# A change to a kernel

A Trainium2 kernel in raw Bass. Each change is traced through the code before it is run; then its result is given, and at the end why.

## The inputs

From the reference program:

~~~python
kernel_name = 'mk_conv_attn_hybrid_d4_conv_nchw128_r4_25f6aa'
~~~

The reference program's inputs, by name, type and shape:

~~~text
x: float32 [16, 32, 16, 16]
L0_conv_w_theta: float32 [4, 32]
L0_conv_w_phi: float32 [4, 32]
L0_conv_w_g: float32 [16, 32]
L0_conv_w_o: float32 [32, 16]
L0_conv_gamma: float32 [1]
L1_conv_gamma: float32 [32]
L1_conv_beta: float32 [32]
L1_conv_W_in: float32 [128, 32]
L1_conv_conv_w: float32 [64, 1, 4]
L1_conv_conv_b: float32 [64]
L1_conv_W_x: float32 [34, 64]
L1_conv_W_dt: float32 [64, 2]
L1_conv_b_dt: float32 [64]
L1_conv_A_log: float32 [64, 16]
L1_conv_D_skip: float32 [64]
L1_conv_W_out: float32 [32, 64]
L1_conv_W_p: float32 [32, 32]
L1_conv_b_p: float32 [32]
L1_conv_s1: float32 [1]
L1_conv_s2: float32 [1]
L2_attn_Wq: float32 [256, 32]
L2_attn_Wk: float32 [256, 32]
L2_attn_Wv: float32 [256, 32]
L2_attn_Wu: float32 [32, 256]
L2_attn_bu: float32 [32]
L2_ffn_router_w: float32 [32, 8]
L2_ffn_router_b: float32 [8]
L2_ffn_expert_w: float32 [8, 32, 32]
L2_ffn_expert_b: float32 [8, 32]
L3_attn_edge_index: int32 [2, 1048576]
L3_attn_edge_values: float32 [1048576]
L3_attn_positions: float32 [65536, 3]
L3_attn_qkv_w: float32 [32, 96]
L3_attn_qkv_b: float32 [96]
L3_attn_proj_w: float32 [32, 32]
L3_attn_proj_b: float32 [32]
L3_attn_gate_w: float32 [4, 1]
L3_attn_gate_b: float32 [4]
L3_ffn_ffn_w1: float32 [33, 19, 32, 128]
L3_ffn_ffn_b1: float32 [33, 19, 128]
L3_ffn_ffn_w2: float32 [33, 19, 128, 32]
L3_ffn_ffn_b2: float32 [33, 19, 32]
L3_ffn_wq: float32 [33, 19, 32, 32]
L3_ffn_wk: float32 [33, 19, 32, 32]
L3_ffn_wv: float32 [33, 19, 32, 32]
L3_ffn_wo: float32 [33, 19, 32, 32]
L3_ffn_attn_mask: bool [33, 19]
L3_ffn_ffn_mask: bool [33, 19]
~~~

## The kernel

This version passes the check below. Parts that the changes do not touch are left out, as marked.

~~~python
from contextlib import ExitStack
from itertools import islice
import concourse.bass as bass
from concourse import mybir
ALU = mybir.AluOpType
ACT = mybir.ActivationFunctionType
F32 = mybir.dt.float32
BF16 = mybir.dt.bfloat16
I32 = mybir.dt.int32
U32 = mybir.dt.uint32
U8 = mybir.dt.uint8
AX_X = mybir.AxisListType.X
AX_XY = mybir.AxisListType.XY
P = 128
C = 32
G = P // C
J = 4
N = 256
NT = J * N
HALF = 512
B = G * J
def broadcast_rows(ap, rows):
    return bass.AP(ap.tensor, ap.offset, [[0, rows]] + [list(x) for x in ap.ap])
def hybrid_kernel(nc, a, out):
    with ExitStack() as ctx:
        def sb(name, shape, dt=F32):
            return ctx.enter_context(nc.sbuf_tensor(name, shape, dt))
        def sem(name):
            return ctx.enter_context(nc.semaphore(name))
        ps = ctx.enter_context(nc.psum_tensor("ps", [P, 8, HALF], F32))
        def bank(k, n=1):
            return ps[:, k:k + n, :].rearrange("p a b -> p (a b)")
# ... lines 33 to 41 left out
        X = sb("X", [P, NT])
        xn = sb("xn", [P, NT])
        sq = sb("sq", [P, NT])
        rstd = sb("rstd", [P, NT])
# ... lines 46 to 66 left out
        S = 16
        PARTS = 3
        BC = PARTS * 2 * S
        w_rows = sb("w_rows", [P, 2, 2, S])
        pick_state = sb("pick_state", [BC, S, 2, 64], BF16)
        skip_diag = sb("skip_diag", [P, P])
        late = sb("late", [P, 32 * P])
        parts = late[0:BC, 0:J * HALF].bitcast(BF16)
        wout_nat = sb("wout_nat", [P, C])
        wout_t = sb("wout_t", [P, C])
        wout_m = sb("wout_m", [P, 1])
        work = sb("work", [P, 23 * NT])
        def area(at, n):
            return work[:, at * NT:(at + n) * NT]
        theta = area(0, 1)
        pool_w = area(1, 1)
        phi_bd = area(2, 1).rearrange("p (j g m) -> p j g m", j=J, g=G)
        gp_bd = area(3, 1).rearrange("p (j g m) -> p j g m", j=J, g=G)
        small = pool_w[:, 0:2 * N].rearrange("p (k j m) -> p k j m", k=2, j=J)
        pixels = lambda t, h: t[:, h * NT:(h + 1) * NT]
        att = area(4, 2)
        att_t = area(6, 2)
        vb = area(8, 1)
        mx0 = sb("mx0", [P, 32])
        sm0 = sb("sm0", [P, 32])
        rs0 = sb("rs0", [P, 32])
        TAPS = 4
        taps_in = area(21, 1)[:, 0:64 * TAPS].rearrange("p (d k) -> p d k", k=TAPS)
        w_taps = area(21, 1)[:, 256:256 + 2 * TAPS * 64].rearrange("p (v k d) -> p v k d", v=2, k=TAPS)
        skip_1 = area(21, 1)[:, 768:768 + P]
        skip_2 = area(21, 1)[:, 896:896 + P]
        u_act = area(5, 4)
        z_act = area(9, 4)
        dt_act = area(13, 4)
        dtu = area(17, 4)
        c_part = [area(1 + k, 1).bitcast(BF16)[:, 0:NT] for k in range(PARTS)]
        minus = sb("minus", [P, P], BF16)
        x1 = sb("x1", [P, J, N + TAPS - 1])
        x2 = sb("x2", [P, J, N + TAPS - 1])
        dA = sb("dA", [P, 2, NT])
        dBu = sb("dBu", [P, 2, NT])
        hst = sb("hst", [P, 2, NT])
# ... lines 109 to 117 stand in the diff
        bn6 = sb("bn6", [P, J, 6])
        bn2 = sb("bn2", [P, J, 2])
        rs4 = sb("rs4", [P, J])
        H2 = 8
        WT = N // C
        wq2 = sb("wq2", [C, H2, C])
        wk2 = sb("wk2", [C, H2, C])
        wv2 = sb("wv2", [C, H2, C])
        wu_nat = sb("wu_nat", [C, H2 * C])
        wu_t = sb("wu_t", [C, H2 * C])
        w_km = sb("w_km", [P, H2, P])
        w_vu = sb("w_vu", [P, H2 * C])
        b_u = sb("b_u", [P, 1])
        band = sb("band", [P, 3, C])
        older, upto, after = band[:, 0, :], band[:, 1, :], band[:, 2, :]
        idle_bf = sb("idle_bf", [P, HALF], BF16)
        zero_bf = sb("zero_bf", [P, P], BF16)
        qm = area(0, 8).rearrange("p (t h q) -> p t h q", h=H2, q=C)
        s2_buf = [area(8 + k, 1) for k in range(3)]
        pt_buf = [area(11 + k, 1) for k in range(2)]
        lu_buf = [area(13 + 2 * k, 2).rearrange("p (g m w q) -> p g m w q", g=G, m=WT, w=2) for k in range(2)]
        vm_buf = [area(19 + k, 1) for k in range(4)]
        PAD = C + N
        xpad = work[:, 17 * NT:17 * NT + J * PAD].rearrange("p (j t) -> p j t", t=PAD)
        UNITS = 2 * J
        SEGS = G * WT
        mx2 = sb("mx2", [P, 2, SEGS])
        sm2 = sb("sm2", [P, 2, SEGS])
        E2 = 8
        r_bd = sb("r_bd", [P, G, E2])
        e_bd = x1[:, :, :].rearrange("p j t -> p (j t)")[:, 0:NT].rearrange("p (e g c) -> p e g c", g=G, c=C)
        rb_all = sb("rb_all", [P, G, E2])
        THIRD = 3 * G * E2
        eb_bd = x2[THIRD:P, 0, 0:P]
        gate_t = area(13, 1)[THIRD:P, :]
        gate_parts = area(13, 1)[0:THIRD, 0:HALF].bitcast(BF16)
        pick_expert = area(18, 1)[0:THIRD, N:N + HALF].bitcast(BF16).rearrange("p (e g c) -> p e g c", e=E2, c=C)
        split = area(17, 1)[:, 0:3 * N // 2].bitcast(BF16).rearrange("p (t k e) -> p t k e", k=3, e=G * E2)
        rank = sb("rank", [P, E2])
        TT = 2 * J
# ... lines 158 to 180 left out
        cand_i = hC[:, 0, 0:SEG].bitcast(U32)
        cand = hC[:, 1, 0:SEG]
        k_a = hC[:, 1, SEG:2 * SEG].bitcast(I32)
        k_b = hC[:, 1, 2 * SEG:3 * SEG].bitcast(I32)
        k_key = hC[:, 1, 3 * SEG:4 * SEG].bitcast(I32)
# ... lines 186 to 202 left out
        col_hot = hC[:, 0, 0:SLOTS * C // 2].bitcast(BF16).rearrange("p (s c) -> p s c", c=C)
# ... lines 204 to 210 left out
        g_x = hC[:, 0, SLOTS * C // 2:SLOTS * C // 2 + GW].bitcast(I32)
        g_u = hC[:, 0, SLOTS * C // 2 + GW:SLOTS * C // 2 + 2 * GW]
# ... lines 213 to 244 left out
        vm3 = [flat2(hst), flat2(hC)]
        SC = G * BL * KN
        k3 = work[:, 6 * NT:6 * NT + J * BL * KN].rearrange("p (s k) -> p s k", k=KN)
        s3 = [work[:, 6 * NT + (j + 1) * SC:6 * NT + (j + 2) * SC] for j in range(J)]
# ... lines 249 to 320 left out
        gathered = sem("gathered")
# ... lines 322 to 388 left out
        act_chain = sem("act_chain")
        bd0_ready = sem("bd0_ready")
        first_ps = sem("first_ps")
        FIRST_PS = dict(theta=1, phi=2, g=3, logits=4, values=6, turned=7, out=9)
        first_sb = sem("first_sb")
        FIRST_SB = dict(theta=1, phi=2, g=3, values=4, exp=5, turned=7)
        pooled = sem("pooled")
        POOLED = dict(phi=1, phi_half=2, g=3)
        shifted0 = sem("shifted0")
        prob0 = sem("prob0")
        norm_in = sem("norm_in")
        centred = sem("centred")
        squared = sem("squared")
        variance = sem("variance")
        rstd_sb = sem("rstd_sb")
        bn_sb = sem("bn_sb")
        rs4_sb = sem("rs4_sb")
        normed = sem("normed")
        w1_dve = sem("w1_dve")
        win_sb = sem("win_sb")
        wdt_ps = sem("wdt_ps")
        x1_sb = sem("x1_sb")
        x12 = sem("x12")
        x2_sb = sem("x2_sb")
        taps_sb = sem("taps_sb")
        xz_ps = sem("xz_ps")
        uz_sb = sem("uz_sb")
        UZ = dict(u=1, z=3)
        dt_ps = sem("dt_ps")
        dt_parts = sem("dt_parts")
        dt_log = sem("dt_log")
        dt_sb = sem("dt_sb")
        dt_later = sem("dt_later")
        dtu_sb = sem("dtu_sb")
        w_rows_sb = sem("w_rows_sb")
        b_rows_ps = sem("b_rows_ps")
        b_rows_sb = sem("b_rows_sb")
        b_out = sem("b_out")
        b_in = [sem(f"b_in{k}") for k in range(4)]
        part_ps = sem("part_ps")
# ... lines 429 to 434 stand in the diff
        dbu_done = sem("dbu_done")
        scan_done = sem("scan_done")
        hc_done = sem("hc_done")
        gated = sem("gated")
        wp_ps = sem("wp_ps")
        x_new = sem("x_new")
        stored = sem("stored")
        block = ctx.enter_context(nc.Block())
        def load_w0(names):
            for g in range(G):
                r = slice(C * g, C * g + C)
                for k, name, rows in names:
                    yield nat0[C * g:C * g + rows, k, r], a["L0_conv_w_" + name]
        QUERY_KEY, VALUE = ((0, "theta", 4), (1, "phi", 4)), ((2, "g", 16),)
        def load_wo():
            for g in range(G):
                r = slice(C * g, C * g + C)
                yield nat0[r, 3, r], a["L1_conv_W_p"]
                yield wo_nat[r, C * g:C * g + 16], a["L0_conv_w_o"]
            yield gamma0[:, :], broadcast_rows(a["L0_conv_gamma"], P)
        def load_w1():
            over = lambda n, v: bass.AP(v.tensor, v.offset, [[0, n]] + [list(x) for x in v.ap])
            split = lambda n, t: t
            col = lambda v: v.rearrange("(c o) -> c o", o=1)
            for dst, name in ((ln_g, "gamma"), (ln_b, "beta"), (b_p[:, :], "b_p")):
                yield split(G, dst), over(G, col(a["L1_conv_" + name]))
            for g in range(G):
                r = slice(C * g, C * g + C)
                yield win_nat[r, :, :], a["L1_conv_W_in"].rearrange("(r e) c -> e r c", e=C)
                k = g % 2
                yield wout_nat[r, :], a["L1_conv_W_out"][:, C * k:C * k + C]
            yield taps_in.rearrange("p d k -> p (d k)"), \
                broadcast_rows(a["L1_conv_conv_w"].rearrange("d o k -> (d o k)"), P)
            yield s1[:, :], broadcast_rows(a["L1_conv_s1"], P)
            yield s2[:, :], broadcast_rows(a["L1_conv_s2"], P)
            for dst, name in ((conv_b, "conv_b"), (b_dt, "b_dt"), (d_skip, "D_skip")):
                yield split(2, dst[:, :]), over(2, col(a["L1_conv_" + name]))
            yield split(2, a_log[:, :]), over(2, a["L1_conv_A_log"])
            for v in range(2):
                r = slice(64 * v, 64 * v + 64)
# ... lines 475 to 491 left out
        n_ex = 16 * len(list(load_experts()))
# ... lines 493 to 511 left out
        n_w3 = 16 * len(list(load_w3()))
        n_w2 = 16 * len(list(load_w2()))
        n_w0 = 16 * len(list(load_w0(QUERY_KEY + VALUE)))
        n_wo = 16 * len(list(load_wo()))
        n_w1 = 16 * len(list(load_w1()))
# ... lines 517 to 569 left out
        def _(sp):
# ... lines 571 to 595 left out
            for r in range(PARTS):
                sp.wait_ge(part_round, r + 1)
                for j in range(J):
                    sp.dma_start(parts[2 * S * r:2 * S * (r + 1), j * NT:(j + 1) * NT],
                                 c_part[r][2 * S * j:2 * S * (j + 1), :]).then_inc(c_in, 16)
            sp.wait_ge(b_out, 16)
            late_weights = load_w3()
            for i in range(J * S):
                j, n = i // S, i % S
# ... lines 605 to 608 left out
                for v in range(2):
                    sp.dma_start(b_buf[i % 4][64 * v:64 * v + 64, :],
                                 broadcast_rows(b_dram[j, S * v + n, :], 64)).then_inc(b_in[i % 4], 16)
# ... lines 612 to 655 left out
        def _(pool):
# ... lines 657 to 718 left out
            for k in range(2):
                for v in range(2):
                    nc.gpsimd.tensor_scalar(w_rows[:, k, v, :], wx_t[:, 2 + k * S:2 + (k + 1) * S],
# ... lines 722 to 726 left out
            nc.gpsimd.tensor_copy(pick_state[:, :, :, :],
                                  diag[0:BC, :].rearrange("p (v n) -> p n v", v=2).unsqueeze(3)
                                  .to_broadcast([BC, S, 2, 64])).then_inc(w_rows_sb, 1)
# ... lines 730 to 744 left out
                link(nc.gpsimd.affine_select(out=upto[r, :], in_=upto[r, :], compare_op=ALU.is_ge,
                                             fill=0.0, base=0, pattern=[[1, C]], channel_multiplier=-1))
                link(nc.gpsimd.affine_select(out=after[r, :], in_=after[r, :], compare_op=ALU.is_gt,
                                             fill=0.0, base=0, pattern=[[-1, C]], channel_multiplier=1))
            pool.wait_ge(bd0_ready, 2)
            for t in (w_q3, w_k3, w_p3):
                link(nc.gpsimd.memset(t[:, :], 0.0))
            link(nc.gpsimd.memset(w_v3, 0.0))
            link(nc.gpsimd.memset(head_scale[:, :], float(C // H3) ** -0.5))
            for g in range(G):
                r = slice(C * g, C * g + C)
                link(nc.gpsimd.affine_select(out=head_scale[r, :], in_=head_scale[r, :],
                                             compare_op=ALU.is_ge, fill=0.0, base=0,
                                             pattern=[[-8, H3]], channel_multiplier=1))
                link(nc.gpsimd.affine_select(out=head_scale[r, :], in_=head_scale[r, :],
                                             compare_op=ALU.is_ge, fill=0.0, base=7,
                                             pattern=[[8, H3]], channel_multiplier=-1))
            nc.gpsimd.memset(b_v3[:, :], 0.0).then_inc(filled, 1)
            pool.wait_ge(filled, FILLED["w3"])
            nc.gpsimd.iota(rank[:, :], pattern=[[-1, E2]], base=E2, channel_multiplier=0,
                           allow_small_or_imprecise_dtypes=True).then_inc(filled, 1)
            def gather(i, done=gathered):
                nc.gpsimd.indirect_dma_start(
                    out=hit[:, i // C, 0, i % C:i % C + 1], out_offset=None,
                    in_=a["L3_attn_edge_values"].rearrange("(e o) -> e o", o=1),
                    in_offset=bass.IndirectOffsetOnAxis(ap=tab_i[:, i:i + 1], axis=0)).then_inc(done, 16)
            def state_input(i):
                j, n = i // S, i % S
                if i == 0:
                    pool.wait_ge(dtu_sb, 1)
                    pool.wait_ge(hot_used, 2)
                    pool.wait_ge(rows_sb, SLOTS // CHUNK)
                pool.wait_ge(b_in[i % 4], 32 * (i // 4 + 1))
                if i >= 2:
                    pool.wait_ge(scan_done, i - 1)
                nc.gpsimd.tensor_tensor(dBu[:, i % 2, :], dtu[:, j * NT:(j + 1) * NT], b_buf[i % 4],
                                        ALU.mult).then_inc(dbu_done, 1)
            def later_delta(j, quarter):
                r = slice(j * NT + quarter * N, j * NT + (quarter + 1) * N)
                pool.wait_ge(dt_log, j + 1)
# ... lines 785 to 790 stand in the diff
                if i + 2 < J * S:
                    state_input(i + 2)
                j, n = i // S, i % S
                if i == GATHER_STEPS[0]:
# ... lines 795 to 800 stand in the diff
            nc.gpsimd.memset(xpad[:, :, 0:C], 0.0).then_inc(filled, 1)
            def spaced_gather(i):
                pool.wait_ge(gathered, 16 * i)
                gather(i)
            for i in range(len(GATHER_STEPS), EARLY - 5):
                spaced_gather(i)
            pool.wait_ge(x_new, 2 * 2)
            pool.wait_ge(w_rows_sb, 1)
            pool.wait_ge(filled, FILLED["alone"])
            for v in range(2):
                nc.gpsimd.tensor_copy(pick_expert[:, :, 2 * v:2 * v + 2, :],
                                      pick_state[:, :, v, 0:C].rearrange("p (q e) c -> p e q c", e=E2))
            link(nc.gpsimd.memset(eb_bd, 0.0))
            nc.gpsimd.memset(e_bd, 0.0).then_inc(filled, 1)
            for i in range(EARLY - 5, EARLY):
                spaced_gather(i)
            pool.wait_ge(over_sb, 1)
            more = pool.value_load(over_i[0:1, 0:1], min_val=0, max_val=P)
            with pool.If(more > 0):
                pool.wait_ge(gathered, 16 * EARLY)
                with pool.Fori(0, EDGES // (P * GW)) as t:
                    for k, dst in ((0, g_row), (1, g_col)):
                        src = a["L3_attn_edge_index"][k, :].rearrange("(t p f) -> t p f", p=P, f=GW)
                        nc.gpsimd.dma_start(dst, src[bass.ds(t, 1), :, :].rearrange(
                            "o p f -> (o p) f")).then_inc(gen_in, 16)
                    pool.wait_ge(gen_done, t + 1)
                    pool.sem_inc(loop_passed, 1)
                pool.wait_ge(tab_dve, 2)
                for i in range(2 * C):
                    gather(i, gathered_again)
                pool.wait_ge(gathered_again, 16 * 2 * C)
            pairs = lambda s: s.rearrange("p (s k) -> p s k", k=C)
            def window_weights(u):
                pool.wait_ge(s2_scale, u + 1)
                nc.gpsimd.tensor_tensor(pairs(s2_buf[u % 3]), pairs(s2_buf[u % 3]),
                                        sm2[:, u % 2, :].unsqueeze(2).to_broadcast([P, SEGS, C]),
                                        ALU.mult).then_inc(s2_prob, 1)
            def window_bands(u):
                src = pt_buf[u % 2].rearrange("p (g m q) -> p g m q", g=G, m=WT)
                dst = lu_buf[u % 2]
                pool.wait_ge(p2_t, u + 1)
                if u >= 2:
                    pool.wait_ge(o2_ps, u - 1)
                nc.gpsimd.tensor_tensor(dst[:, :, :, 0, :], src,
                                        upto.unsqueeze(1).unsqueeze(1).to_broadcast([P, G, WT, C]), ALU.mult)
                nc.gpsimd.tensor_tensor(dst[:, :, 0:WT - 1, 1, :], src[:, :, 1:, :],
                                        after.unsqueeze(1).unsqueeze(1).to_broadcast([P, G, WT - 1, C]),
                                        ALU.mult).then_inc(p2_sb, 1)
            units_gathers = iter(range(EARLY, 2 * C))
            for u in range(UNITS):
                window_weights(u)
                if u >= 1:
                    window_bands(u - 1)
# ... lines 854 to 859 stand in the diff
            pool.wait_ge(hit_sb, 1)
            for k in range(2):
                nc.gpsimd.dma_start(bias_dram[k, :].rearrange("(s p c) -> p s c", s=2, c=C),
                                    hit[:, :, k, :]).then_inc(bias_out, 16)
            pool.wait_ge(bias_out, 32)
            for h in range(H3):
                for k, dst in ((0, wgt), (1, msk)):
                    nc.gpsimd.dma_start(dst[C * h:C * h + C, :, 0:C],
                                        bias_dram[k, :].rearrange("(b q c) -> q b c", b=BL, c=C)
                                        ).then_inc(bias_in, 16)
            pool.wait_ge(x_new, 2 * 3)
            nc.gpsimd.iota(code_base, pattern=[[-4 * NOPS, NB], [-4, NOPS]], base=4 * STEPS,
                           channel_multiplier=0, allow_small_or_imprecise_dtypes=True).then_inc(filled, 1)
            def block_weights(j):
                keys = s3[j].rearrange("p (s k) -> p s k", k=KN)
                a_ = a3[j].rearrange("p (s k) -> p s k", k=C)
                pool.wait_ge(s3_sums, j + 1)
                nc.gpsimd.tensor_tensor(a_, keys[:, :, 0:C], mx3[:, j, :].unsqueeze(2)
                                        .to_broadcast([P, G * BL, C]), ALU.add).then_inc(a3_node, 1)
                pool.wait_ge(a3_node, j + 1)
                nc.gpsimd.tensor_tensor(a_, a_, sm3[:, j, :].unsqueeze(2).to_broadcast([P, G * BL, C]),
                                        ALU.mult).then_inc(a3_sb, 1)
            for j in range(J - 1):
                block_weights(j)
        @block.scalar
        def _(act):
            def edge_floats(c):
                act.wait_ge(dma_e[c], 32)
                last = nc.scalar.activation(e_key[c], e_row[c], ACT.Copy, scale=-65536.0)
                if c > 0:
                    last = nc.scalar.activation(e_col[c].bitcast(F32), e_col[c], ACT.Copy)
                last.then_inc(row_sb, 1)
            act.wait_ge(filled, FILLED["nat"])
            for dst, src in load_w0(QUERY_KEY):
                nc.scalar.dma_start(dst, src).then_inc(dma_w0, 16)
            edge_floats(0)
            act.wait_ge(first_ps, FIRST_PS["theta"])
            nc.scalar.activation(theta, bank(0, 2), ACT.Copy).then_inc(first_sb, 1)
            act.wait_ge(filled, FILLED["bd"])
            for k, dst, groups in ((0, phi_bd, 2), (1, gp_bd, G)):
                act.wait_ge(pooled, POOLED["g" if k else "phi"])
                for g in range(groups):
                    r = slice(C * g, C * g + C)
                    last = nc.scalar.activation(dst[r, :, g, :], small[r, k, :, :], ACT.Copy)
# ... lines 904 to 906 left out
            nc.scalar.activation(vb, bank(0, 2), ACT.Copy).then_inc(first_sb, 1)
# ... lines 908 to 910 left out
            for h in range(2):
                act.wait_ge(first_ps, FIRST_PS["turned"] + h)
                nc.scalar.activation(pixels(att_t, h), bank(2 * h, 2), ACT.Copy).then_inc(first_sb, 1)
# ... lines 914 to 922 left out
            def norm_square(k, h):
                act.wait_ge(centred, 2 * k - 1 + h)
                nc.scalar.activation(sq[:, half(h)], bank(h), ACT.Square).then_inc(squared, 1)
# ... lines 926 to 947 left out
            def gate_input(q):
                part, jp = q // 2, q % 2
                dst = (u_act, z_act)[part][:, 2 * jp * NT:2 * (jp + 1) * NT].rearrange("p (j g t) -> p g j t", j=2, g=G)
# ... lines 951 to 963 left out
            def delta_parts(j):
                r = slice(j * NT, (j + 1) * NT)
# ... lines 966 to 971 left out
            def delta_log(j):
                r = slice(j * NT, (j + 1) * NT)
                act.wait_ge(dt_parts, j + 1)
                link(nc.scalar.activation(dt_act[:, r], dt_act[:, r], ACT.Exp, scale=-1.0))
                nc.scalar.activation(dt_act[:, r], dt_act[:, r], ACT.Ln, bias=1.0).then_inc(dt_log, 1)
            def round_part(r):
                act.wait_ge(part_ps, r + 1)
                nc.scalar.activation(c_part[r], bank(6, 2), ACT.Copy).then_inc(part_round, 1)
            delta_parts(0)
            delta_parts(1)
            delta_log(0)
            act.wait_ge(b_rows_ps, 1)
            nc.scalar.activation(b_rows, bank(4, 2), ACT.Copy).then_inc(b_rows_sb, 1)
            round_part(0)
            delta_parts(2)
            round_part(1)
            delta_parts(3)
            round_part(2)
            for j in range(1, J):
                delta_log(j)
            def state_decay(i):
                j, n = i // S, i % S
                if i == 0:
                    act.wait_ge(dA_zero, 1)
                    act.wait_ge(dt_sb, 1)
                elif n == 0:
                    act.wait_ge(dt_later, 4 * j)
                if i >= 2:
                    act.wait_ge(scan_done, i - 1)
                src = dt_act[:, j * NT:(j + 1) * NT].rearrange("p (b t) -> p b t", t=N)
                dst = dA_ps[i % 2].rearrange("p (b t) -> p b t", t=N)
                nc.scalar.activation(dst[:, :, 1:], src[:, :, 1:], ACT.Exp,
                                     scale=a_neg[:, n:n + 1]).then_inc(dA_sb, 1)
            state_decay(0)
            state_decay(1)
            act.wait_ge(planes_ps, 1)
            for k in range(2):
                last = nc.scalar.activation(planes[:, 2 * k:2 * k + 2, :], plane_pair(k), ACT.Copy)
            last.then_inc(planes_sb, 1)
            act.wait_ge(b_out, 16)
            act.wait_ge(planes_t, 1)
# ... lines 1013 to 1020 stand in the diff
            for g in range(G):
                r = slice(C * g, C * g + C)
                nc.scalar.activation(w_km[r, :, r], bank(6)[r, 0:H2 * C].rearrange("p (h c) -> p h c", c=C),
                                     ACT.Copy, scale=float(C) ** -0.5)
            nc.scalar.activation(w_vu[:, :], bank(7)[:, 0:H2 * C], ACT.Copy).then_inc(w2_sb, 1)
            norm_steps(3, eps5)
            def first_queries(h):
                act.wait_ge(qm_ps, h + 1)
                nc.scalar.activation(qm[:, 0:2 * WT, h, :], bank(4 + h).rearrange("p (t q) -> p t q", q=C),
                                     ACT.Copy).then_inc(qm_sb, 1)
            def query_pair(k):
                h, i = QM_PAIRS[k]
                act.wait_ge(qm_ps, 4 + k + 1)
                nc.scalar.activation(qm[:, 2 * WT * i:2 * WT * (i + 1), h:h + 2, :].rearrange("p t h q -> p h t q"),
                                     bank(6, 2).rearrange("p (h t q) -> p h t q", h=2, q=C),
                                     ACT.Copy).then_inc(qm_sb, 1)
            def window_keys(u):
                act.wait_ge(s2_ps, u + 1)
                if u >= 3:
                    act.wait_ge(p2_t, u - 2)
                nc.scalar.activation(s2_buf[u % 3].rearrange("p (s k) -> p s k", k=C),
                                     bank(0, 4).rearrange("p (s w k) -> p s w k", w=2, k=C)[:, :, 1, :],
                                     ACT.Copy).then_inc(s2_copied, 1)
            for h in range(4):
                first_queries(h)
            window_keys(0)
            for u in range(UNITS):
                if u < 3:
                    query_pair(2 * u)
                act.wait_ge(s2_shifted, u + 1)
                nc.scalar.activation(s2_buf[u % 3], s2_buf[u % 3], ACT.Exp).then_inc(s2_exp, 1)
                if u < UNITS - 1:
                    window_keys(u + 1)
                if u < 3:
                    query_pair(2 * u + 1)
            norm_steps(4, eps5)
            act.wait_ge(lg_shifted, 1)
            nc.scalar.activation(gate[:, :, :], gate[:, :, :], ACT.Exp).then_inc(lg_exp, 1)
            for h in range(2):
                act.wait_ge(gate_ps, h + 1)
                nc.scalar.activation(gate_parts[:, half(h)], bank(h)[0:THIRD, :], ACT.Copy,
                                     scale=-1.0).then_inc(gate_copied, 1)
            nc.scalar.activation(gate_t, bank(0, 2)[THIRD:P, :], ACT.Copy).then_inc(gate_copied, 1)
            norm_steps(5, eps5)
            act.wait_ge(dma_w3, n_w3)
            link(nc.scalar.activation(b_qh[:, :], head_scale[:, :], ACT.Copy, scale=b_q3[:, :]))
# ... lines 1067 to 1080 left out
            def block_out(j):
                act.wait_ge(o3_ps, j + 1)
                nc.scalar.activation(o3[:, j * N:(j + 1) * N], bank(4 + j % 2)[:, 0:N],
                                     ACT.Copy).then_inc(o3_sb, 1)
# ... lines 1085 to 1096 left out
            with ExitStack() as nest:
                i = every_step(nest, act, active)
                code, attends, feeds = step_flags(act, active)
                with act.If(attends > 0):
                    hold(act, attn_pe, ATTN_PE * i + 1)
                    nc.scalar.activation(q4, bank(0, 2), ACT.Copy).then_inc(attn_act, 1)
                    hold(act, attn_pe, ATTN_PE * i + 2)
                    nc.scalar.activation(v4.rearrange("p (g t) -> p g t", g=G), ps[:, 4:8, 0:N],
                                         ACT.Copy).then_inc(attn_act, 1)
# ... lines 1106 to 1114 left out
                    nc.scalar.activation(y4, bank(2, 2), ACT.Copy).then_inc(attn_act, 1)
                with act.Else():
                    act.sem_inc(attn_act, ATTN_ACT)
                with act.If(feeds > 0):
                    hold(act, dma_b1, 16 * i + 16)
                    for g in range(2):
                        hold(act, ffn_pe, FFN_PE * i + g + 1)
                        nc.scalar.activation(hid[:, g * NT:(g + 1) * NT], bank(2 * g, 2), ACT.Relu,
# ... lines 1123 to 1132 left out
        def _(dve):
            link = chained(dve, dve_chain)
            V = nc.vector
            EH = NT
# ... lines 1137 to 1287 left out
                for k in range(k3_ - 2, -1, -1):
                    link(V.scalar_tensor_tensor(number, number, float(1 << SYMBOL), symbols[:, :, k, :],
                                                ALU.mult, ALU.add))
                link(V.tensor_tensor(number, number, base.unsqueeze(2).to_broadcast([P, G, 2 * C]), ALU.add))
                link(V.scalar_tensor_tensor(number, weights, 0.0, number, ALU.is_gt, ALU.mult))
                return V.tensor_reduce(dst, number.rearrange("p g c -> p c g"), AX_X, ALU.max)
            sort_slots(k_key.bitcast(F32), SLOTS // 8, link)
            link(V.tensor_reduce(over[:, 0:1], cand.rearrange("p (s e) -> p s e", e=8)[:, :, 7:8]
                                 .rearrange("p s e -> p (s e)"), AX_X, ALU.max))
            link(V.tensor_scalar(over[:, 0:1], over[:, 0:1], FAR, None, ALU.add))
            link(V.tensor_reduce(over[:, 1:2], k_key.bitcast(F32), AX_X, ALU.max))
            link(V.tensor_tensor(over[:, 0:1], over[:, 0:1], over[:, 1:2], ALU.max))
            link(V.tensor_scalar(over[:, 0:1], over[:, 0:1], 0.0, None, ALU.is_gt))
            link(V.tensor_scalar(weight[:, :], weight[:, :], 23, None, ALU.logical_shift_left))
            slot_fields(SLOTS, p_base[:, 0:1], link).then_inc(cols_sb, 1)
            dve.wait_ge(cols_sb, 1)
            for q in range(SLOTS // CHUNK):
                if q >= 2:
                    dve.wait_ge(hot_used, q - 1)
                if q < 2:
                    weigh_planes(V, q % 2, q)
                    hot_rows(q % 2, q).then_inc(rows_sb, 1)
                else:
                    dve.wait_ge(dt_log, 1)
                    V.tensor_tensor(dt_act[:, 0:NT], dt_act[:, 0:NT], dtu[:, 0:NT], ALU.add).then_inc(dt_sb, 1)
                    dve.wait_ge(dt_sb, 1)
                    V.tensor_tensor(dtu[:, 0:NT], dt_act[:, 0:NT], u_act[:, 0:NT], ALU.mult).then_inc(dtu_sb, 1)
                    dve.wait_ge(dt_parts, J)
                    dve.wait_ge(b_rows_sb, 1)
                    V.memset(dA_ps[0][:, 0:NT:N], 0.0)
                    V.memset(dA_ps[1][:, 0:NT:N], 0.0).then_inc(dA_zero, 1)
                    hot_rows(q % 2, q).then_inc(rows_sb, 1)
                    weigh_planes(V, q % 2, q).then_inc(rows_sb, 1)
            def state_scan(i):
                k = i % 2
                dve.wait_ge(dbu_done, i + 1)
                dve.wait_ge(dA_sb, i + 1)
                if i == 1:
                    dve.wait_ge(planes_ps, 1)
                if i == 2:
# ... lines 1328 to 1333 stand in the diff
                r = slice(j * NT, (j + 1) * NT)
                dve.wait_ge(y_ps, S * (j + 1))
                V.tensor_tensor(z_act[:, r], z_act[:, r], bank(6, 2), ALU.mult).then_inc(gated, 1)
            state_scan(0)
            for i in range(J * S):
                j, n = i // S, i % S
                k = i % 2
                if i + 1 < J * S:
                    state_scan(i + 1)
                if i == 0:
                    dve.wait_ge(turned_sb, 1)
                    V.tensor_copy(over_i[:, :], bank(7)[0:1, HALF - 1:HALF]).then_inc(over_sb, 1)
                dve.wait_ge(scan_done, i + 1)
# ... lines 1347 to 1353 stand in the diff
                if n == 0 and j > 0:
                    gate_group(j - 1)
            gate_group(J - 1)
            dve.wait_ge(dma_w2, n_w2)
            V.transpose(wu_t[:, :], wu_nat[:, :]).then_inc(wu_ready, 1)
            for h in range(2):
                link(norm_half(2, h, xn))
                V.tensor_scalar(xn[:, half(h)], xn[:, half(h)], ln_g, ln_b, ALU.mult,
                                ALU.add).then_inc(normed, 1)
            for h in range(2):
                dve.wait_ge(wp_ps, h + 1)
                V.scalar_tensor_tensor(X[:, half(h)], bank(4 + h), b_p[:, :], X[:, half(h)], ALU.add,
                                       ALU.add).then_inc(x_new, 1)
            more = dve.value_load(over_i[0:1, 0:1], min_val=0, max_val=P)
            with dve.If(more > 0):
                flink = chained(dve, gen_frame)
                dve.wait_ge(gathered, 16 * EARLY)
                flink(V.memset(tab[:, :], 0.0))
                GEN = 45
                with dve.Fori(0, EDGES // (P * GW)) as t:
                    inside = [0]
                    def glink(ins):
                        inside[0] += 1
                        ins.then_inc(gen_chain, 1)
                        dve.wait_ge(gen_chain, GEN * t + inside[0])
                        dve.sem_inc(loop_passed, 1)
                    dve.wait_ge(gen_in, 32 * t + 32)
                    glink(V.tensor_tensor(g_x, g_row, g_col, ALU.bitwise_xor))
                    glink(V.scalar_tensor_tensor(g_u, g_x, 8.0, g_row, ALU.mult, ALU.max))
                    glink(V.scalar_tensor_tensor(k_b[:, 0:GW], g_row, float(C), g_x, ALU.mult, ALU.add))
                    glink(V.tensor_scalar(k_b[:, 0:GW], k_b[:, 0:GW], CELLS - 1, 13, ALU.bitwise_and,
                                          ALU.logical_shift_left))
                    glink(V.tensor_copy(k_a[:, 0:GW], rows_at[:, 0:GW]))
                    glink(V.tensor_tensor(k_b[:, 0:GW], k_b[:, 0:GW], k_a[:, 0:GW], ALU.bitwise_or))
                    glink(V.tensor_scalar(k_a[:, 0:GW], g_u, float(N), -1.0, ALU.is_lt, ALU.mult))
                    glink(V.tensor_scalar(k_b[:, 0:GW], k_b[:, 0:GW], 1 << 30, None, ALU.bitwise_or))
                    glink(V.tensor_tensor(k_key[:, 0:GW], k_b[:, 0:GW], k_a[:, 0:GW], ALU.bitwise_and))
                    sort_slots(k_key[:, 0:GW].bitcast(F32), GW // 8, glink)
                    glink(slot_fields(GW, p_base[:, 1:2], glink))
                    hot_rows(0, 0)
# ... lines 1394 to 1628 left out
            with ExitStack() as nest:
# ... lines 1630 to 1659 left out
                with dve.If(feeds > 0):
                    hold(dve, dma_b1, 16 * i + 16)
                    for g in range(2, G):
                        hold(dve, ffn_pe, FFN_PE * i + g + 1)
                        V.tensor_scalar(hid[:, g * NT:(g + 1) * NT], bank(2 * g, 2), b1_4, 0.0, ALU.add,
# ... lines 1665 to 1687 left out
        def _(pe):
# ... lines 1689 to 1750 left out
            def channel_variance(k):
                for h in range(2):
                    pe.wait_ge(squared, 2 * k - 1 + h)
                    one_half(2, averager[:, :], sq, h).then_inc(variance, 1)
# ... lines 1755 to 1807 left out
            for j in range(J):
                if j % 2 == 0:
                    pe.wait_ge(uz_sb, UZ["z"] + j // 2)
                both_halves((4, 6, 0, 2)[j], w_dt[:, :], u_act[:, j * NT:(j + 1) * NT]).then_inc(dt_ps, 1)
            def state_rows(k, at):
                for h in range(2):
                    for j in range(J):
                        last = T.matmul(bank(at + h)[2 * S * j:2 * S * (j + 1), :],
                                        w_rows[:, k, :, :].rearrange("p v n -> p (v n)"),
                                        u_act[:, j * NT + h * HALF:j * NT + (h + 1) * HALF], start=True,
# ... lines 1818 to 1821 left out
                for h in range(2):
                    last = T.matmul(bank(6 + h), minus[:, :], c_part[r - 1][:, half(h)], start=False,
                                    stop=r == PARTS - 1, skip_group_check=True)
                last.then_inc(part_ps, 1)
            pe.wait_ge(dt_parts, 1)
            state_rows(0, 4).then_inc(b_rows_ps, 1)
            pe.wait_ge(dt_parts, 2)
            state_rows(1, 6).then_inc(part_ps, 1)
            for r in range(1, PARTS):
                part_left(r)
            pe.wait_ge(dt_parts, J)
            pe.wait_ge(part_round, PARTS)
            clear_planes()
            pe.wait_ge(cols_sb, 1)
            T.matmul(bank(7)[0:1, HALF - 1:HALF], over[:, 0:1], one_col[:, :], start=True, stop=True,
                     skip_group_check=True)
            def take_chunk(q):
                ends = q == SLOTS // CHUNK - 1
                pe.wait_ge(rows_sb, q + 2 if ends else q + 1)
                put_chunk(q % 2, ends).then_inc(planes_ps if ends else hot_used, 1)
            for q in range(SLOTS // CHUNK):
                take_chunk(q)
            pe.wait_ge(planes_sb, 1)
            turn_planes().then_inc(planes_t, 1)
            def spread_c(i):
                j, n = i // S, i % S
                if i == 0:
                    pe.wait_ge(c_in, 16 * PARTS * J)
                    pe.wait_ge(turned_sb, 1)
                for h in range(2):
                    last = T.matmul(bank(2 + h), pick_state[:, n, :, :].rearrange("p v i -> p (v i)"),
                                    parts[:, j * NT + h * HALF:j * NT + (h + 1) * HALF],
                                    start=True, stop=True)
                last.then_inc(c_ps, 1)
            def add_state(i):
                j, n = i // S, i % S
                if n == 0:
                    if j > 0:
                        pe.wait_ge(gated, j)
                    for h in range(2):
# ... lines 1862 to 1867 stand in the diff
                last.then_inc(y_ps, 1)
# ... lines 1869 to 1874 stand in the diff
            pe.wait_ge(scan_done, J * S - 1)
            for h in range(2):
                for w, src in ((skip_1, x1), (skip_2, x2)):
                    T.matmul(bank(h), w, src[:, 2 * h:2 * h + 2, TAPS - 1:], start=(src is x1), stop=False,
                             skip_group_check=True)
            add_state(J * S - 1)
            pe.wait_ge(gated, J)
            for b in range(B):
                j, g = b // G, b % G
                last = T.matmul(bank(j // 2)[C * g:C * g + C, N * (j % 2):N * (j % 2) + N], wout_t[:, :],
                                z_act[:, b * N:(b + 1) * N], start=False, stop=True, skip_group_check=True)
                if b % 8 == 7:
                    last.then_inc(centred, 1)
            channel_variance(2)
            pe.wait_ge(dma_w2, n_w2)
            pe.wait_ge(wu_ready, 1)
            for h in range(H2):
                for g in range(G):
                    r = slice(C * g, C * g + C)
                    T.matmul(bank(6)[r, C * h:C * h + C], wq2[:, h, :], wk2[:, h, :], start=True, stop=True)
                    last = T.matmul(bank(7)[r, C * h:C * h + C], wv2[:, h, :], wu_t[:, C * h:C * h + C],
                                    start=True, stop=True)
            last.then_inc(w2_ps, 1)
            for h in range(2):
                pe.wait_ge(normed, h + 1)
                one_half(4, bd0[:, 3, :], xn, h).then_inc(wp_ps, 1)
            def stream_norm(k, news, free):
                for h in range(2):
                    pe.wait_ge(x_new, 2 * news - 1 + h)
                    one_half(0, centerer[:, :], X, h).then_inc(centred, 1)
                keep_warm(1, free)
                for h in range(2):
                    pe.wait_ge(squared, 2 * k - 1 + h)
                    one_half(2, averager[:, :], sq, h).then_inc(variance, 1)
                keep_warm(6, free)
            pe.wait_ge(over_sb, 1)
            more = pe.value_load(over_i[0:1, 0:1], min_val=0, max_val=P)
            with pe.If(more > 0):
                pe.wait_ge(w2_sb, 1)
                with pe.Fori(0, EDGES // (P * GW)) as t:
# ... lines 1915 to 2094 left out
            def last_variance(h):
                pe.wait_ge(squared, 2 * 6 - 1 + h)
                one_half(2, averager[:, :], sq, h).then_inc(variance, 1)
# ... lines 2098 to 2117 left out
            with ExitStack() as nest:
# ... lines 2119 to 2160 left out
                with pe.If(feeds > 0):
# ... lines 2162 to 2173 left out
                    for g in (0, 2, 1, 3):
# ... lines 2175 to 2178 left out
                        for h in range(2):
                            last = T.matmul(bank(h)[C * g:C * g + C, :], w2_4,
                                            hid[:, g * NT + h * HALF:g * NT + (h + 1) * HALF],
# ... lines 2182 to 2219 left out
~~~

## The check

Each version is built for the chip and then run in the instruction-level simulator with its race detector on. The run must end, and the outputs must be finite and agree with the reference within bounds. A version can fail by a data race, a semaphore race, a deadlock, NaN or inf, wrong values, a read of memory that it has not written, or a refusal by the build. The simulator fills memory that was never written with NaN and refuses most reads of bytes that still belong to an earlier tile.

## Change 1, to the kernel above

~~~diff
--- before.py
+++ after.py
@@ -109,9 +109,11 @@
         h_buf = [hst[:, 1, :], hst[:, 0, :], area(22, 1)]
         hC = sb("hC", [P, 2, NT])
         b_sb = sb("b_sb", [P, 2, NT])
-        EARLY = 2 * C - 11
-        GATHER_STEPS = [4, 5, 7, 8, 10, 11, 13, 14, 15] + \
-            [S * j + n for j in (1, 2) for n in range(14) if n % 3] + list(range(3 * S, J * S))
+        EARLY = 2 * C - 24
+        GATHER_STEPS = list(range(5, J * S, 2))
+        SHARE_STEPS = list(range(6, J * S, 2))
+        POOL_COLS = (128, 128, 128, 224)
+        c_sb = [sq[:, k * 256:(k + 1) * 256] for k in range(3)]
         b_buf = [b_sb[:, 0, :], area(4, 1), dA[:, 0, :], dA[:, 1, :]]
         b_rows = area(0, 1)
         b_dram = nc.dram_tensor("b_rows_all", [J, 2 * S, NT], F32, kind="Internal").ap()
@@ -429,6 +431,8 @@
         part_round = sem("part_round")
         c_in = sem("c_in")
         c_ps = sem("c_ps")
+        c_copied = sem("c_copied")
+        hc_pool = sem("hc_pool")
         y_ps = sem("y_ps")
         dA_zero = sem("dA_zero")
         dA_sb = sem("dA_sb")
@@ -785,6 +789,14 @@
                 nc.gpsimd.tensor_tensor(dt_act[:, r], dt_act[:, r], dtu[:, r], ALU.add).then_inc(dt_later, 1)
                 pool.wait_ge(dt_later, 4 * (j - 1) + quarter + 1)
                 link(nc.gpsimd.tensor_tensor(dtu[:, r], dt_act[:, r], u_act[:, r], ALU.mult))
+            def state_share(i):
+                k = SHARE_STEPS.index(i)
+                w = POOL_COLS[i // S]
+                pool.wait_ge(scan_done, i + 1)
+                pool.wait_ge(c_copied, k + 1)
+                pool.wait_ge(y_ps, i - 1)
+                nc.gpsimd.tensor_tensor(hC[:, i % 2, NT - w:], h_buf[i % 3][:, NT - w:], c_sb[k % 3][:, 0:w],
+                                        ALU.mult).then_inc(hc_pool, 1)
             state_input(0)
             state_input(1)
             for i in range(J * S):
@@ -795,6 +807,8 @@
                     pool.wait_ge(tab_dve, 1)
                 if i in GATHER_STEPS:
                     gather(GATHER_STEPS.index(i))
+                if i in SHARE_STEPS:
+                    state_share(i)
                 if j + 1 < J and n % 3 == 0 and n < 12:
                     later_delta(j + 1, n // 3)
             assert J * S == 2 * C
@@ -854,6 +868,9 @@
                 for i in islice(units_gathers, 2 if u % 3 == 1 else 1):
                     gather(i)
             window_bands(UNITS - 1)
+            for i in units_gathers:
+                pool.wait_ge(gathered, 16 * i)
+                gather(i)
             pool.wait_ge(gathered, 16 * 2 * C)
             nc.gpsimd.tensor_tensor(hit[:, :, 0, :], hit[:, :, 0, :], hit[:, :, 1, :],
                                     ALU.mult).then_inc(hit_sb, 1)
@@ -1013,8 +1030,17 @@
             for k in range(2):
                 last = nc.scalar.activation(turned[:, 2 * k:2 * k + 2, :], plane_pair(k), ACT.Copy)
             last.then_inc(turned_sb, 1)
+            def state_out(i):
+                k = SHARE_STEPS.index(i)
+                w = POOL_COLS[i // S]
+                act.wait_ge(c_ps, i + 1)
+                if k >= 3:
+                    act.wait_ge(hc_pool, k - 2)
+                nc.scalar.activation(c_sb[k % 3][:, 0:w], bank(2, 2)[:, NT - w:], ACT.Copy).then_inc(c_copied, 1)
             for i in range(2, J * S):
                 state_decay(i)
+                if i - 1 in SHARE_STEPS:
+                    state_out(i - 1)
             norm_steps(2, eps5)
             act.wait_ge(w2_ps, 1)
             act.wait_ge(filled, FILLED["w2"])
@@ -1328,6 +1354,8 @@
                     dve.wait_ge(planes_t, 1)
                 if i >= 3:
                     dve.wait_ge(hc_done, i - 2)
+                if i - 3 in SHARE_STEPS:
+                    dve.wait_ge(hc_pool, SHARE_STEPS.index(i - 3) + 1)
                 V.tensor_tensor_scan(h_buf[i % 3], dA_ps[k], dBu[:, k, :], 0.0, ALU.mult,
                                      ALU.add).then_inc(scan_done, 1)
             def gate_group(j):
@@ -1347,7 +1375,11 @@
                 dve.wait_ge(c_ps, i + 1)
                 if i >= 2:
                     dve.wait_ge(y_ps, i - 1)
-                V.tensor_tensor(hC[:, k, :], h_buf[i % 3], bank(2, 2), ALU.mult).then_inc(hc_done, 1)
+                if i in SHARE_STEPS:
+                    dve.wait_ge(c_copied, SHARE_STEPS.index(i) + 1)
+                cols = NT - POOL_COLS[j] if i in SHARE_STEPS else NT
+                V.tensor_tensor(hC[:, k, 0:cols], h_buf[i % 3][:, 0:cols], bank(2, 2)[:, 0:cols],
+                                ALU.mult).then_inc(hc_done, 1)
                 if i == 1:
                     link(planes_to_table(tab[:, :], g_base[:, 0, :], link, turned, table_at))
                     table_indices(link).then_inc(tab_dve, 1)
@@ -1862,6 +1894,8 @@
                         T.matmul(bank(6 + h), skip_diag[:, :],
                                  u_act[:, j * NT + h * HALF:j * NT + (h + 1) * HALF], start=True, stop=False)
                 pe.wait_ge(hc_done, i + 1)
+                if i in SHARE_STEPS:
+                    pe.wait_ge(hc_pool, SHARE_STEPS.index(i) + 1)
                 for h in range(2):
                     last = T.matmul(bank(6 + h), ident[:, :], hC[:, i % 2, h * HALF:(h + 1) * HALF],
                                     start=False, stop=(n == S - 1))
@@ -1869,6 +1903,8 @@
             for i in range(J * S):
                 if i >= 1:
                     pe.wait_ge(hc_done, i)
+                if i - 1 in SHARE_STEPS:
+                    pe.wait_ge(c_copied, SHARE_STEPS.index(i - 1) + 1)
                 spread_c(i)
                 if i >= 1:
                     add_state(i - 1)
~~~

### Trace

1. The hunks in diff order.
- Constants: `EARLY` becomes 64-24 = 40. `GATHER_STEPS` is 5,7,…,63 (30 entries) and `SHARE_STEPS` is 6,8,…,62 (29 entries). `c_sb` is three 256-column pieces of `sq`.
- Two new semaphores, `c_copied` and `hc_pool`.
- Pool: `state_share` writes the tail of `hC[:, i % 2]` from `h_buf` and `c_sb`; it is called after the gather of a step.
- Pool: leftover gathers after `window_bands(UNITS - 1)`.
- ScalarE: `state_out` copies the tail of `bank(2, 2)` into `c_sb`.
- VectorE: `state_scan` waits on `hc_pool`; the product is cut to `cols` columns and waits on `c_copied`.
- TensorE: `add_state` waits on `hc_pool`; the loop waits on `c_copied` before `spread_c`.

2. Gather counts. The steps loop issues gathers 0..29. `range(len(GATHER_STEPS), EARLY - 5)` gives 30..34, and the second spaced loop gives 35..39, so 40 are issued when the overflow branch may wait for `16 * EARLY` = 640. The units iterator holds 40..63. The unit loop takes two at u = 1, 4, 7 and one at the other five, 11 in all, 40..50. The new loop then takes 51..63, with `pool.wait_ge(gathered, 16 * i)`: at i = 51 the target is 816 and exactly 51 gathers are issued, so only full completion meets it. The last wait is `16 * 2 * C` = 1024, which 64 gathers reach. The previous constants gave 43 step gathers and 53 early ones, leaving 11 for the units, so the same arithmetic holds. The table is awaited at step 5 by `pool.wait_ge(tab_dve, 1)`; VectorE produces it at its step 1. Whether the table's bytes are rewritten during the slightly longer tail stands in left-out lines.

3. Legality. `state_share` has only SBUF operands: `hC`, `h_buf`, `c_sb`, all fp32 and on 128 partitions. The Trainium skill's PSUM page bars GpSimd from PSUM, and that is why ScalarE first copies `bank(2, 2)[:, NT - w:]`. Widths are 128 or 224, within a 256-column slot; three slots end at column 768 of 1024. The output and both inputs have w columns. Growth in SBUF is nil.

4. Does ScalarE read bank 3 while another engine uses it? The tail starts at column 896 or 800, so it lies in bank 3, and VectorE's 0:cols also reaches bank 3. Two readers of one bank and quadrant collide. For i = 6, `state_out(6)` waits `c_ps` >= 7. VectorE's product 6 waits `c_copied` >= 1, after the copy has completed. `spread_c(7)` waits `hc_done` >= 7 and `c_copied` >= 1. For i = 48, index 21, both wait for 22. For i = 62, index 28, both wait for 29, and `spread_c(63)` comes after. VectorE's product 5 ended before `spread_c(6)` by `hc_done` >= 6. Every pairing on the bank is ordered.

5. Is a `c_sb` slot overwritten too early? Copy k overwrites the slot of k-3, whose reader brings `hc_pool` to k-2, and `act.wait_ge(hc_pool, k - 2)` asks for that. At k = 3 it is 1; at k = 28 it is 26. The pool read waits `c_copied` >= k+1.

6. Is `sq` free? Its printed writer is `norm_square` on ScalarE and its printed reader is the variance matmul. Norm 1 comes before the scan. `norm_square(2, 0)` waits `centred` >= 3, which TensorE gives only after `add_state(62)` has waited `hc_pool` >= 29, so the last pool read is over. No data needed after norm 2 can sit in `sq` across the scan, since norm 2 overwrites it anyway. A short-lived alias in left-out lines cannot be judged.

7. `h_buf`. Pool reads `h_buf[i % 3]` after `scan_done` >= i+1. Scan i+3 overwrites it and waits `hc_pool` at index(i)+1: scan 9 waits for 1 (share 6), scan 63 for share 60, index 27, waits for 28. `hc_done` covers VectorE's half. Share 62 has no later scan; reuse of `area(22, 1)` and `hst` comes after TensorE's wait for 29, through `centred` and the norm.

8. `hC`. Shares are even, so only slot 0 is split. Pool at i waits `y_ps` >= i-1, which is `add_state(i - 2)`; at 6 that is 5, after add_state(4). That matmul had waited `hc_done`, so VectorE's older write is ordered too. At 48 the pool part grows from 128 to 224 columns and covers columns 800..895 that VectorE wrote at 46: `y_ps` >= 47 follows `hc_done` >= 47. VectorE's 0:cols and Pool's tail meet at NT-w with no gap or overlap. `add_state(6)` waits for both `hc_done` >= 7 and `hc_pool` >= 1, so the full row is read once written. Odd steps keep all 1024 columns on VectorE.

9. Do the new waits form a cycle? Trip 8:
- VectorE at loop 8 first issues scan 9, needing `dA_sb` 10, `dbu_done` 10, `hc_pool` 1.
- ScalarE issues `state_decay(9)` (needs `scan_done` 8, i.e. scan 7) before `state_out(8)`, so dA 9 is not behind the copy.
- Pool makes dBu 9 in its trip 7, after share 6, which needs scan 6, copy 6 and `y_ps` 5.
- Copy 8 needs `spread_c(8)`, which needs product 7 and, by queue order, `add_state(6)`, hence share 6.
- Product 8 then needs copy 8. Share 8 comes after dBu 10, which needs `scan_done` 9, i.e. scan 8.

Followed back, each chain leads to earlier steps.

10. Group boundary, i = 16. `state_decay(16)` waits `dt_later` >= 4, given in Pool's trip 9; that trip needs no decay past 10. VectorE's product 16 waits `y_ps` >= 15 and copy 16, and copy 16 follows `state_decay(17)`, needing scan 15. `gate_group(0)` follows and waits `y_ps` >= 16: `add_state(15)` runs in TensorE's trip 16 after `spread_c(16)` and needs no share. `add_state(16)` waits `gated` >= 1, then share 16, which needs scan 16, copy 16 and `y_ps` 15. No cycle.

11. Last trip. ScalarE's loop at i = 63 does decay 63, then `state_out(62)`. Pool's trip 62 does share 62; TensorE's trip 63 does `spread_c(63)` and `add_state(62)`. Step 63 has no share. Increments total 29 on both semaphores, the largest awaited value, each from one engine.

12. Weighing. Values are unchanged: the copy is fp32 and the product is the same multiply. The riskiest new access is ScalarE's read of bank 3 beside VectorE's, closed by `dve.wait_ge(c_copied, SHARE_STEPS.index(i) + 1)`; next is the borrowing of `sq`, closed by the `hc_pool` wait ahead of `centred`. What remains is unseen aliases. The forecast is a pass.

Verdict before the run: it passes the check (chance of passing: 84 in 100).

### Result

The version passed the check. It also gave the right result on a Trainium2 chip.

## Why change 1 passed

A near version failed with a semaphore race:

~~~text
SemaphoreRace: Pool (I-1536) waits for semaphore $134 gathered >= 800, which can be met by Pool (I-1224) (incremented it to 640), Pool (I-1459) (incremented it to 656), Pool (I-1467) (incremented it to 672), Pool (I-1470) (incremented it to 688), Pool (I-1478) (incremented it to 704), Pool (I-1487) (incremented it to 720), Pool (I-1496) (incremented it to 736), Pool (I-1499) (incremented it to 752), Pool (I-1508) (incremented it to 768), Pool (I-1517) (incremented it to 784), Pool (I-1526) (incremented it to 800) and also by Pool (I-1459) (incremented it to 656), Pool (I-1467) (incremented it to 672), Pool (I-1470) (incremented it to 688), Pool (I-1478) (incremented it to 704), Pool (I-1487) [cut]
~~~

From that version to this one:

~~~diff
--- before.py
+++ after.py
@@ -870,5 +870,5 @@
             window_bands(UNITS - 1)
             for i in units_gathers:
-                pool.wait_ge(gathered, 16 * (i - 1))
+                pool.wait_ge(gathered, 16 * i)
                 gather(i)
             pool.wait_ge(gathered, 16 * 2 * C)
~~~

The place tested by the near version is the tail of gathers. With `EARLY = 2 * C - 24` = 40, the unit loop issues gathers 40 to 50, so 51 have been issued when `for i in units_gathers:` starts at i = 51. `pool.wait_ge(gathered, 16 * i)` asks for 816, which is 51 times 16. Only the complete set of increments reaches that, and the next gather is not issued before it does. The same holds up to i = 63, and the last wait asks for 1024 with 64 issued.

The near version had `16 * (i - 1)`. At i = 51 that is 800 while gather 50 may still be in flight, so different sets of completions can meet it, as the message says: `gathered >= 800, which can be met by` differing increments. The rule comes from the message; the Trainium skill's DMA page agrees that an in-flight DMA's early engine increments can fill another's count.

The split product also holds. On the share steps VectorE reads `bank(2, 2)` only after `c_copied`, ScalarE reuses a `c_sb` piece after `hc_pool` reaches k - 2, and `add_state` waits for both `hc_done` and `hc_pool` before reading `hC`.

The trace in hindsight. The forecast was right. Step 2 decided it: it counted 40 early gathers, 11 in the unit loop and 13 after, and found the wait of 816 at i = 51 equal to everything issued. That is the line whose weaker form failed. Steps 4 to 11 closed the bank, slot and cycle questions with waits that recount correctly.

Step 12 ranked the bank 3 read as the riskiest, and the near version does not test that one. Steps 2 and 6 left two doubts on left-out lines: a rewrite of the table before the later gathers, and another alias of `sq`. The pass settles both for the simulator on the paths that ran, and the chip gave the right result.

To carry over. When a change moves indirect DMAs from one issue loop to another, count how many have been issued at each wait on their shared semaphore. Check that the awaited value equals 16 times that count, or that each DMA left out of it is issued only after the counted ones have completed, since otherwise a wait one DMA short can be met by different increments.
